# A change to a kernel

A Trainium2 kernel in raw Bass. Each change is traced through the code before it is run; then its result is given, and at the end why.

## The inputs

From the reference program:

~~~python
kernel_name = 'mk_macaron_d1_jaxref_r4_aebc8a'
_drawn_inputs = setup_inputs
def setup_inputs(seed: int=0):
    np.random.seed(seed)
    _w = jnp.asarray
    def _L0_attn_setup():
        import jax, jax.numpy as jnp
        import numpy as np
        NUM_HEADS = 16
        LN_EPS = 1e-05
        FEAT_EPS = 0.0001
        key = jax.random.key(seed)
        ks = jax.random.split(key, 4)
        B, L, D = (2, 512, 256)
        scale = 0.02
        return {'x': jax.random.normal(ks[0], (B, L, D), dtype=jnp.float32), 'Wqkv': jax.random.normal(ks[1], (3 * D, D), dtype=jnp.float32) * scale, 'bqkv': jnp.zeros((3 * D,), dtype=jnp.float32), 'Wout': jax.random.normal(ks[2], (D, D), dtype=jnp.float32) * scale, 'bout': jnp.zeros((D,), dtype=jnp.float32), 'gamma': jnp.ones((D,), dtype=jnp.float32), 'beta': jnp.zeros((D,), dtype=jnp.float32)}
    _L0_attn_in = _L0_attn_setup()
    def _L0_ffn_setup():
        import jax, jax.numpy as jnp
        import numpy as np
        BLOCK = 16
        _GRID = jnp.array([0.0, 0.5, 1.0, 1.5, 2.0, 3.0, 4.0, 6.0], dtype=jnp.float32)
        _MID = jnp.array([0.25, 0.75, 1.25, 1.75, 2.5, 3.5, 5.0], dtype=jnp.float32)
        def fp4_quant_dequant(x):
            shape = x.shape
            xb = x.reshape(shape[:-1] + (shape[-1] // BLOCK, BLOCK))
            scale = jnp.max(jnp.abs(xb), axis=-1, keepdims=True) / 6.0
            scale = jnp.maximum(scale, jnp.float32(1e-12))
            xn = xb / scale
            idx = jnp.searchsorted(_MID, jnp.abs(xn))
            q = _GRID[idx] * jnp.sign(xn) * scale
            return q.reshape(shape)
        def fp4_linear(x, w):
            xq = fp4_quant_dequant(x)
            wq = fp4_quant_dequant(w)
            return jnp.einsum('bsk,nk->bsn', xq, wq)
        key = jax.random.key(seed)
        k1, k2, k3, k4 = jax.random.split(key, 4)
        H, I = (256, 704)
        x = jax.random.normal(k1, (4, 1024, H), dtype=jnp.float32)
        w_gate = jax.random.normal(k2, (I, H), dtype=jnp.float32) * 0.02
        w_up = jax.random.normal(k3, (I, H), dtype=jnp.float32) * 0.02
        w_down = jax.random.normal(k4, (H, I), dtype=jnp.float32) * 0.02
        return {'x': x, 'w_gate': w_gate, 'w_up': w_up, 'w_down': w_down}
    _L0_ffn_in = _L0_ffn_setup()
    _d = {'L0_attn_x': _L0_attn_in['x'], 'L0_attn_Wqkv': _L0_attn_in['Wqkv'], 'L0_attn_bqkv': _L0_attn_in['bqkv'], 'L0_attn_Wout': _L0_attn_in['Wout'], 'L0_attn_bout': _L0_attn_in['bout'], 'L0_attn_gamma': _L0_attn_in['gamma'], 'L0_attn_beta': _L0_attn_in['beta'], 'L0_ffn_w_gate': _L0_ffn_in['w_gate'], 'L0_ffn_w_up': _L0_ffn_in['w_up'], 'L0_ffn_w_down': _L0_ffn_in['w_down']}
    _x0 = _d['L0_attn_x']
    _d['L0_attn_x'] = jax.random.normal(jax.random.fold_in(jax.random.key(seed), 1), (16, 1024, 256), dtype=_x0.dtype)
    del _x0
    return _d
def setup_inputs(seed=0):
    import zlib
    import numpy as np
    out = dict(_drawn_inputs(seed))
    spreads = {'L0_attn_bqkv': (0.0, 0.1),
     'L0_attn_bout': (0.0, 0.1),
     'L0_attn_gamma': (1.0, 0.2),
     'L0_attn_beta': (0.0, 0.1)}
    factors = {'L0_ffn_w_gate': 3.281, 'L0_ffn_w_up': 3.259, 'L0_ffn_w_down': 3.286}
    for name, (base, spread) in spreads.items():
        noise = np.random.default_rng([zlib.crc32(name.encode()), seed]).standard_normal(out[name].shape)
        drawn = base * np.exp(spread * noise) if base else spread * noise
        out[name] = jnp.asarray(drawn.astype(out[name].dtype))
    for name, factor in factors.items():
        out[name] = (out[name] * factor).astype(out[name].dtype)
    return out
~~~

## The kernel

This version passes the check below. Parts that the changes do not touch are left out, as marked.

~~~python
from contextlib import ExitStack
import concourse.bass as bass
from concourse import mybir
F32 = mybir.dt.float32
F16 = mybir.dt.float16
BF16 = mybir.dt.bfloat16
I16 = mybir.dt.int16
I32 = mybir.dt.int32
ALU = mybir.AluOpType
ACT = mybir.ActivationFunctionType
AXX = mybir.AxisListType.X
RMAX = bass.bass_isa.ReduceOp.max
P = 128
D = 256
DC = D // P
INNER = 704
WP = 88
WT = INNER // WP
BLK = 16
XB = D // BLK
HB = INNER // BLK
HEADS, E = 16, 16
LN_EPS = 1e-5
FEAT_EPS = 1e-4
# ... lines 25 to 32 left out
HLC = HL // P
HIC = -(-INNER // P)
# ... lines 35 to 41 left out
def column(ap, t):
    return ap[:, bass.ds(t, 1)]
def valid(t, n):
    return not isinstance(t, int) or 0 <= t < n
# ... lines 46 to 57 left out
def macaron(nc, x, wqkv, bqkv, wout, bout, gamma, beta, wg, wu, wd, out):
    B, L, _ = x.shape
    N = B * L // P
# ... lines 61 to 63 left out
    with ExitStack() as whole:
        def sem(name):
            return whole.enter_context(nc.semaphore(name))
        def sbuf(name, shape, dt=F32, scope=whole):
            return scope.enter_context(nc.sbuf_tensor(name, shape, dt))
        x_sb = sbuf("x_sb", [P, N, D])
# ... lines 70 to 73 left out
        unscale = sbuf("unscale", [P, 4])
        ident = sbuf("ident", [P, P])
        ident16 = sbuf("ident16", [P, P], F16)
        minus_half = sbuf("minus_half", [P, 1])
# ... lines 78 to 82 left out
        attn_added = sem("attn_added")
        ffn_sems = {n: sem("ffn_" + n) for n in FFN_SEMS}
        for half in range(2):
# ... lines 86 to 90 left out
def prepare_ffn(nc, sem, sbuf, x_sb, wg, wu, wd, wgu_hi, wgu_lo, wd_hi, wd_lo, unscale, ident, ident16, minus_half, eps, minus_one, offsets):
    NG = WT * XB
    ND = DC * HB
    with ExitStack() as scope:
        def sb(name, shape, dt=F32):
            return sbuf(name, shape, dt, scope)
        names = ("gate", "up", "down")
        rows = (WP, WP, P)
# ... lines 99 to 101 left out
        scale = [sb(f"scale_{n}", [r, b]) for n, r, b in zip(names, rows, nblk)]
# ... lines 103 to 118 left out
        ps = scope.enter_context(nc.psum_tensor("ps_prep", [P, 4, 1024], F16))
# ... lines 120 to 152 left out
            def then(ins):
                nonlocal n_step
                n_step += 1
                ins.then_inc(step, 1)
                dve.wait_ge(step, n_step)
# ... lines 158 to 193 left out
        def _(pe):
            pe.wait_ge(ident_done, 4)
            for s, (w, width, src, _) in enumerate(sets):
# ... lines 197 to 199 left out
                for j, a in enumerate(src):
                    last = nc.tensor.transpose(ps[:, s % 4, j * width:(j + 1) * width], a, ident16[:width, :width])
                last.then_inc(t_done, 1)
        @block.scalar
        def _(act):
            for w in range(3):
                act.wait_ge(val_ready, w + 1)
                if w < 2:
                    last = nc.scalar.activation(hi[w], value(w), ACT.Copy)
                else:
                    for a in (0, INNER):
                        last = nc.scalar.activation(hi[2][:, :, a:a + INNER], value(w), ACT.Copy)
# ... lines 212 to 224 left out
X_AHEAD = 4
W = INNER + D
def ffn(nc, S, sbuf, N, half, x_sb, x_t, out_t, wgu_hi, wgu_lo, wd_hi, wd_lo, unscale, minus_half, eps, minus_one, offsets,
        x_loaded, attn_added, stored):
    base, round_base = half * N, half * (N + X_AHEAD)
    AHEAD, BEHIND = 6, 6
    with ExitStack() as scope:
        def sb(name, shape, dt=F32):
            return sbuf(f"ffn{half}_{name}", shape, dt, scope)
        def pair(name, shape, dt=F32):
            return [sb(f"{name}{j}", shape, dt) for j in range(2)]
        def psum(name, shape, dt=F32):
            return scope.enter_context(nc.psum_tensor(f"ffn{half}_{name}", shape, dt))
# ... lines 238 to 242 left out
        scale = pair("scale", [P, W // BLK])
        y = sb("y", [P, W])
        quarter = sb("quarter", [P, W], I16)
        odd = sb("odd", [P, W], F16)
# ... lines 247 to 261 left out
        def ready(eng, name, t, k=1, per=1):
            eng.wait_ge(S[name], (t + base) * per + k)
        def freed(eng, name, t, bufs, per=1):
            before = t + base - bufs + 1
            if not (isinstance(before, int) and before <= 0):
                eng.wait_ge(S[name], before * per)
        def turned(eng, name, t, par):
            eng.wait_ge(S[name + ("_even", "_odd")[par]], (t + base - par) * 8 + 16)
# ... lines 270 to 274 left out
        def round_freed(eng, name, r, bufs):
            before = r + X_AHEAD + round_base - bufs + 1
# ... lines 277 to 285 left out
        def _(sp):
# ... lines 287 to 291 left out
            def step(i, par):
                tx, th, tl, to = i + 2, i - 2, i + 14, i - 6
# ... lines 294 to 316 left out
        def _(dve):
            def step(i, par):
                oth = 1 - par
                th, tx, ta = i, i + X_AHEAD, i - 4
# ... lines 321 to 336 left out
                    nc.vector.tensor_scalar(scale[par][:, at], amax[:, at], 1.0 / (6.0 * HALF_MIN), MIN_SCALE / HALF_MIN, ALU.mult, ALU.max).then_inc(S["scale"], 1)
# ... lines 338 to 349 left out
                if back:
# ... lines 351 to 355 left out
                    nc.vector.tensor_scalar(q[oth][:, back].bitcast(I16), odd[:, back].bitcast(I16), TO_CODE, TO_CODE, ALU.add, ALU.subtract).then_inc(S["q"], 1)
# ... lines 357 to 360 left out
                if valid(tx, N):
                    ready(dve, "x_scale_hi", tx)
                    nc.vector.tensor_tensor(x_scale_lo[par][:], scale[par][:, HB:], x_scale_hi[par][:], ALU.subtract).then_inc(S["x_scale_lo"], 1)
                if valid(th - 1, N):
                    ready(dve, "h_scale_hi", th - 1)
                    nc.vector.scalar_tensor_tensor(h_scale_lo[oth][:], scale[oth][:, 0:HB], h_rpow2[oth][:], h_scale_hi[oth][:], ALU.mult, ALU.subtract).then_inc(S["h_scale_lo"], 1)
# ... lines 367 to 370 left out
                if valid(th, N):
                    ready(dve, "h_pow2", th)
                    nc.vector.tensor_scalar(h_rpow2[par][:].bitcast(I32), h_pow2[par][:].bitcast(I32), -1.0, RPOW2_BITS, ALU.mult, ALU.add).then_inc(S["h_rpow2"], 1)
            pipeline(dve, step, N, AHEAD, BEHIND)
        @block.gpsimd
        def _(pool):
            def step(i, par):
                th, tx, ts = i - 2, i + 2, i + 5
                oth = 1 - par
                if valid(ts, N):
                    ready(pool, "var", ts)
                    freed(pool, "xn", ts, 2)
                    nc.gpsimd.tensor_tensor(rstd[oth][:], var[oth][:], eps[:], ALU.add).then_inc(S["var_eps"], 1)
                    ready(pool, "var_eps", ts)
                    nc.gpsimd.tensor_tensor(rstd[oth][:], rstd[oth][:], minus_half[:], ALU.pow).then_inc(S["rstd"], 1)
# ... lines 386 to 404 left out
        def _(act):
            def step(i, par):
                oth = 1 - par
                tg, ts, tm, tn = i, i - 1, i + 6, i + 5
                back = in_round(i - 1)
                if valid(tg, N):
                    ready(act, "gate_done", tg)
                    freed(act, "h", tg, 1)
                    nc.scalar.activation(silu[:], ps_gu[par][:, 0:INNER], ACT.Silu, scale=unscale[:, 0:1]).then_inc(S["silu"], 1)
                if back:
                    round_ready(act, "y", i - 1)
                    round_freed(act, "odd", i - 1, 1)
                    nc.scalar.activation(quarter[:, back], y[:, back], ACT.Identity, bias=offsets[:, 0:1], scale=4.0 / HALF_MIN).then_inc(S["quarter"], 1)
                if valid(tm, N):
                    if half == 0:
                        act.wait_ge(x_loaded, (tm + 1) * 16)
                    else:
                        act.wait_ge(attn_added, tm + 1)
                    freed(act, "shift", tm, 2)
                    nc.scalar.activation(scaled_x[:], x_sb[:, tm, :], ACT.Copy, scale=-1.0 / (16.0 * D), accum_out=neg_mean[par][:]).then_inc(S["neg_mean"], 1)
# ... lines 425 to 427 left out
                if valid(ts, N):
                    ready(act, "h_rpow2", ts)
                    freed(act, "h_split", ts, 2)
                    nc.scalar.activation(h_scale_hi[oth][:], scale[oth][:, 0:HB], ACT.Copy, scale=h_rpow2[oth][:]).then_inc(S["h_scale_hi"], 1)
                    nc.scalar.activation(column(h_unscale, ts), h_pow2[oth][:], ACT.Copy, scale=unscale[:, 2:3]).then_inc(S["h_unscale"], 1)
                if valid(tm, N):
                    nc.scalar.activation(squares[par][:], x_sb[:, tm, :], ACT.Square, bias=neg_mean[par][:], scale=1.0 / 16.0, accum_out=var[par][:]).then_inc(S["var"], 1)
# ... lines 435 to 437 left out
                if back:
                    round_ready(act, "quarter", i - 1)
                    round_freed(act, "q", i - 1, 1)
                    nc.scalar.activation(odd[:, back], quarter[:, back], ACT.Identity, bias=offsets[:, 1:2], scale=HALF_MIN / 4.0).then_inc(S["odd"], 1)
                if valid(tn, N):
                    nc.scalar.activation(hx[oth][:, INNER:], x_sb[:, tn, :], ACT.Identity, bias=shift[oth][:], scale=rstd[oth][:]).then_inc(S["xn"], 1)
            pipeline(act, step, N, AHEAD, BEHIND)
        @block.tensor
        def _(pe):
            def step(i, par):
                tg, td = i, i - 4
                if valid(tg, N):
# ... lines 450 to 452 left out
                    terms = [(c, wgu_hi, c % DC) for c in range(2 * DC)] + [(c, wgu_lo, c) for c in range(DC)]
                    for s, (a, b) in enumerate(GU_SLICES):
                        for n, (c, w, k) in enumerate(terms):
                            last = nc.tensor.matmul(ps_gu[par][:, a:b], xT[par][:, c, :], w[:, k, a:b], start=(n == 0), stop=(n == len(terms) - 1))
                        if s == 1:
                            last.then_inc(S["gate_done"], 1)
                    last.then_inc(S["up_done"], 1)
                if valid(td, N):
                    turned(pe, "hT", td, par)
                    freed(pe, "added", td, 1)
                    terms = [(c, wd_hi) for c in range(HLC)] + [(c, wd_lo) for c in range(HIC)]
                    for n, (c, w) in enumerate(terms):
                        last = nc.tensor.matmul(ps_down[:, 0:D], hT[par][:, c, :], w[:, c, :], start=(n == 0), stop=(n == len(terms) - 1))
# ... lines 466 to 472 stand in the diff
PAIRS = P // (2 * E)
VW = E + 1
def attention(nc, sem, sbuf, N, CH, x_sb, wqkv, bqkv, wout, bout, gamma, beta, ident, ident16, minus_half, minus_one, eps, ffn_added, attn_added):
    with ExitStack() as scope:
        def sb(name, shape, dt=F32, into=scope):
            return sbuf("attn_" + name, shape, dt, into)
        def pair(name, shape, dt=F32):
            return [sb(f"{name}{j}", shape, dt) for j in range(2)]
        def psum(name, shape, dt=F32, into=scope):
            return into.enter_context(nc.psum_tensor("attn_" + name, shape, dt))
        S = {n: sem("attn_" + n) for n in ATTN_SEMS}
        wqkv_hi = sb("wqkv_hi", [P, DC, 3 * D], F16)
        wqkv_lo = sb("wqkv_lo", [P, DC, 3 * D], F16)
        unscale = sb("unscale", [P, 2])
        wout_hi = sb("wout_hi", [P, DC, D], F16)
        wout_lo = sb("wout_lo", [P, DC, D], F16)
        o_scale = sb("o_scale", [P, 2])
        bqk3 = sb("bqk3", [P, 2 * D], BF16)
        one = sb("one", [P, 1])
        v_bias = sb("v_bias", [P, D])
        rows = sb("rows", [P, 3, D])
        causal = sb("causal", [P, SUB])
# ... lines 495 to 510 stand in the diff
        shift = pair("shift", [P, 1])
        xn = sb("xn", [P, D])
        x_hl = pair("x_hl", [P, 2 * D], F16)
# ... lines 514 to 525 stand in the diff
        den, rden = sb("den", [P, HEADS]), sb("rden", [P, HEADS])
        o = sb("o", [P, D])
        o_hl = pair("o_hl", [P, 2 * D], F16)
        oT = pair("oT", [P, 2 * DC, P], F16)
# ... lines 530 to 540 stand in the diff
        SET_UP = 5
        block = scope.enter_context(nc.Block())
        def ready(eng, name, t, k=1, per=1):
            eng.wait_ge(S[name], t * per + k)
        def freed(eng, name, t, bufs, per=1):
            before = t - bufs + 1
            if not (isinstance(before, int) and before <= 0):
# ... lines 548 to 554 stand in the diff
            return diag[:].rearrange("p c h -> p (c h)").unsqueeze(2).to_broadcast([P, HEADS, VW])
        def placed(eng, t, par):
            eng.wait_ge(S[("v_eo_even", "v_eo_odd")[par]], (t - par) * 32 + 64)
        def turned(eng, name, t, par):
            eng.wait_ge(S[name + ("_even", "_odd")[par]], (t - par) * 8 + 16)
        def turned_before(eng, name, t, par):
            if not (isinstance(t, int) and t < 2):
                turned(eng, name, t - 2, par)
        @block.sync
        def _(sp):
            def step(i, par):
                tx, tv, to, oth = i + 3, i + 1, i - 1, 1 - par
                even_odd = ("_even", "_odd")[oth]
                if valid(tv, N):
# ... lines 569 to 572 left out
                    for s in range(2):
                        for a in range(2):
                            sp.dma_start(v_eo[oth][half(a), s, a], v_nat[oth][half(s), a]).then_inc(S["v_eo" + even_odd], 16)
# ... lines 576 to 579 left out
                    sp.sem_inc(S["turn"], 1)
                    sp.dma_start_transpose(xT[oth][:], x_hl[oth][:]).then_inc(S["xT" + even_odd], 16)
                if valid(to, N):
                    ready(sp, "o_split", to)
                    sp.sem_inc(S["turn"], 1)
                    freed(sp, "proj_done", to, 2)
                    sp.sem_inc(S["turn"], 1)
                    sp.dma_start_transpose(oT[oth][:], o_hl[oth][:]).then_inc(S["oT" + even_odd], 16)
            sp.wait_ge(set_up, SET_UP)
            pipeline(sp, step, N, AHEAD, BEHIND, ATTN_TURN)
        @block.vector
# ... lines 591 to 638 stand in the diff
                    ready(dve, "den", tm)
                    nc.vector.reciprocal(rden[:], den[:]).then_inc(S["rden"], 1)
                    ready(dve, "rden", tm)
                    freed(dve, "o_split", tm, 1)
                    nc.vector.scalar_tensor_tensor(o[:].rearrange("p (h e) -> p h e", e=E), ps_num[:, :, 0:E], o_scale[:, 0:1],
# ... lines 644 to 651 stand in the diff
                    nc.vector.tensor_tensor(first[:], half_state(0), own_head(), ALU.mult).then_inc(S["kv_first"], 1)
                if valid(i, N) and not (isinstance(i, int) and i == N - 1):
                    freed(dve, "before", i, 1)
                    nc.vector.scalar_tensor_tensor(second[:], half_state(1), column(keep, i + 1), own_head(), ALU.mult, ALU.mult).then_inc(S["kv_second"], 1)
            dve.wait_ge(set_up, SET_UP)
            pipeline(dve, step, N, AHEAD, BEHIND, ATTN_TURN)
        @block.gpsimd
        def _(pool):
            nc.gpsimd.memset(before[0][:], 0.0).then_inc(set_up, 1)
            for j in range(2):
                nc.gpsimd.memset(v_nat[j][:], 1.0).then_inc(set_up, 1)
                nc.gpsimd.memset(v_eo[j][:], 0.0).then_inc(set_up, 1)
# ... lines 664 to 670 stand in the diff
                if valid(tn, N):
                    ready(pool, "stats", tn)
                    freed(pool, "xn", tn, 2)
                    nc.gpsimd.tensor_tensor(rstd[oth][:], mv[oth][:, 1:2], eps[:], ALU.add).then_inc(S["var"], 1)
                if valid(to, N):
                    ready(pool, "kv_first", to)
                    if not (isinstance(to, int) and to == 0):
                        pool.wait_ge(S["before"], to)
                    freed(pool, "num_done", to, 2)
                    nc.gpsimd.tensor_tensor(mid[oth][:], before[oth][:], first[:], ALU.add).then_inc(S["mid"], 1)
                if valid(i, N):
                    k = expo[par][:, DC:2 * DC, :].rearrange("p c (s t) -> p c s t", s=2)
                    nc.gpsimd.tensor_scalar(k_eo[par][:, :, :, 0, :], k, FEAT_EPS, even[:], ALU.add, ALU.mult).then_inc(S["k_even"], 1)
                    nc.gpsimd.tensor_scalar(k_eo[par][:, :, :, 1, :], k, FEAT_EPS, odd[:], ALU.add, ALU.mult).then_inc(S["k_odd"], 1)
                if valid(tn, N):
                    ready(pool, "var", tn)
                    nc.gpsimd.tensor_tensor(rstd[oth][:], rstd[oth][:], minus_half[:], ALU.pow).then_inc(S["rstd"], 1)
                if valid(tz, N):
                    ready(pool, "z_stats", tz)
                    if not (isinstance(tz, int) and tz < 2):
                        pool.wait_ge(attn_added, tz - 1)
# ... lines 692 to 705 stand in the diff
                if valid(to, N):
                    ready(pool, "o_hi", to)
                    nc.gpsimd.tensor_tensor(o_hl[oth][:, D:], o[:], o_hl[oth][:, 0:D], ALU.subtract).then_inc(S["o_split"], 1)
            pipeline(pool, step, N, AHEAD, BEHIND, ATTN_TURN)
        @block.scalar
        def _(act):
            def step(i, par):
# ... lines 713 to 736 stand in the diff
                    nc.scalar.activation(xn[:], x_sb[:, tn, :], ACT.Identity, bias=shift[oth][:], scale=rstd[oth][:]).then_inc(S["xn"], 1)
                    ready(act, "xn", tn)
                    turned_before(act, "xT", tn, oth)
                    nc.scalar.activation(x_hl[oth][:, 0:D], xn[:], ACT.Copy).then_inc(S["x_hi"], 1)
                if valid(to, N):
                    ready(act, "o_ready", to)
                    turned_before(act, "oT", to, oth)
                    nc.scalar.activation(o_hl[oth][:, 0:D], o[:], ACT.Copy).then_inc(S["o_hi"], 1)
            pipeline(act, step, N, AHEAD, BEHIND, ATTN_TURN)
        def three_terms(aT, hi, lo):
            return [(aT[:, c], w[:, c % DC]) for c, w in [(c, hi) for c in range(2 * DC)] + [(c, lo) for c in range(DC)]]
        @block.tensor
# ... lines 749 to 761 stand in the diff
                    terms = three_terms(xT[oth], wqkv_hi, wqkv_lo)
                    for col in range(2 * DC):
                        at = slice(col * P, (col + 1) * P)
                        nc.tensor.matmul(ps_qk[:, col, :], bqk3[:, at], ones3[:], start=True, stop=False)
# ... lines 766 to 774 stand in the diff
                if valid(tn, N):
                    ready(pe, "mid", tn)
                    if not (isinstance(tn, int) and tn == 0):
                        pe.wait_ge(S["before"], tn)
                    ready(pe, "q_feat", tn)
                    placed(pe, tn, oth)
                    ready(pe, "masked", tn)
                    freed(pe, "o_ready", tn, 1)
                    for c in range(DC):
# ... lines 784 to 803 stand in the diff
                    ready(pe, "v_nat", i)
                    freed(pe, "kv_first", i, 1)
                    if not (isinstance(i, int) and i == 0):
                        pe.wait_ge(S["kv_second"], i)
                    for c in range(DC):
                        for s in range(2):
                            own = v_nat[par][half(s), :, c * PAIRS:(c + 1) * PAIRS, :].rearrange("p a j w -> p j a w")
# ... lines 811 to 828 stand in the diff
        raw_qkv, raw_out = raw[:, 0:QT, :], raw[:, QT:, :]
        hi = sbuf("qkvo_hi", [P, QT + DC, D], F16, scope)
        lo = sbuf("qkvo_lo", [P, QT + DC, D], F16, scope)
        top, gtop, pow2, up2 = [sbuf("qkvo_" + n, [P, 2], F32, scope) for n in ("top", "gtop", "pow2", "up2")]
        v_top, o_up, o_down = [sbuf("qkvo_" + n, [P, 1], F32, scope) for n in ("v_top", "o_up", "o_down")]
        bqk_rows = sbuf("bqk_rows", [3, 2 * D], F32, scope)
        spare3 = sbuf("spare3", [3, 2, 2 * D], F32, scope)
# ... lines 836 to 848 stand in the diff
        def _(sp):
            sp.dma_start(raw_qkv, wqkv.rearrange("(t p) k -> p t k", p=P)).then_inc(loaded, 16)
            sp.dma_start(raw_out, wout.rearrange("(t p) k -> p t k", p=P)).then_inc(loaded, 16)
            sp.dma_start(bqk_rows[:], bqkv[0:2 * D].unsqueeze(0).to_broadcast([3, 2 * D])).then_inc(loaded, 16)
            for a in range(2):
                of_a = bqkv[2 * D:3 * D].rearrange("(j a e) -> a j e", a=2, e=E)[a]
                sp.dma_start(v_bias[:, a * P:(a + 1) * P].rearrange("p (j e) -> p j e", e=E), of_a.unsqueeze(0).to_broadcast([P, HEADS // 2, E])).then_inc(loaded, 16)
            for j, v in enumerate((bout, gamma, beta)):
                sp.dma_start(rows[:, j, :], v.unsqueeze(0).to_broadcast([P, D])).then_inc(loaded, 16)
        @block.gpsimd
        def _(pool):
            nc.gpsimd.memset(causal_all[:], 1.0).then_inc(filled, 1)
            nc.gpsimd.memset(diag[:], 1.0).then_inc(filled, 1)
            nc.gpsimd.memset(keep[:], 1.0).then_inc(filled, 1)
            nc.gpsimd.memset(feat_eps[:], FEAT_EPS).then_inc(done, 1)
            nc.gpsimd.memset(ones3[:], 1.0).then_inc(done, 1)
            nc.gpsimd.memset(bqk3[:], 0.0).then_inc(zero_rows, 1)
            nc.gpsimd.memset(bout3[:], 0.0).then_inc(zero_rows, 1)
            nc.gpsimd.memset(one[:], 1.0).then_inc(done, 1)
            pool.wait_ge(filled, 3)
            nc.gpsimd.affine_select(out=causal_all[:], in_=causal_all[:], compare_op=ALU.is_ge, fill=0.0, base=0,
                                    pattern=[[1, P]], channel_multiplier=-1).then_inc(causal_ready, 1)
            nc.gpsimd.affine_select(out=diag[:], in_=diag[:], compare_op=ALU.is_ge, fill=0.0, base=0,
                                    pattern=[[0, DC], [-E, 2 * PAIRS]], channel_multiplier=1).then_inc(chosen, 1)
            pool.wait_ge(chosen, 1)
            nc.gpsimd.affine_select(out=diag[:], in_=diag[:], compare_op=ALU.is_ge, fill=0.0, base=E - 1,
                                    pattern=[[0, DC], [E, 2 * PAIRS]], channel_multiplier=-1).then_inc(diag_ready, 1)
            nc.gpsimd.memset(keep[:].rearrange("p (b c) -> p b c", c=CH)[:, :, 0:1], 0.0).then_inc(done, 1)
# ... lines 877 to 879 left out
        def _(dve):
            n_step = 0
            def then(ins):
                nonlocal n_step
                n_step += 1
                ins.then_inc(step, 1)
                dve.wait_ge(step, n_step)
            dve.wait_ge(loaded, 16 * LOADS)
            parts = (slice(0, QT), slice(QT, QT + DC))
            for w, at in enumerate(parts):
                last = nc.vector.tensor_reduce(top[:, w:w + 1], raw[:, at, :].rearrange("p t k -> p (t k)"), AXX, ALU.max, apply_absolute_value=True)
            last.then_inc(top_ready, 1)
            then(nc.vector.tensor_reduce(v_top[:], v_bias[:], AXX, ALU.max, apply_absolute_value=True))
            dve.wait_ge(causal_ready, 1)
            for a in range(2):
                at = slice(a * SUB, (a + 1) * SUB)
# ... lines 896 to 905 stand in the diff
            then(nc.vector.tensor_scalar(pow2[:], gtop[:], 1e-30, None, ALU.max))
            then(nc.vector.scalar_tensor_tensor(o_down[:], pow2[:, 0:1], float(D), v_top[:], ALU.mult, ALU.add))
            for p2 in (pow2, o_down):
                then(nc.vector.tensor_scalar(p2[:].bitcast(I32), p2[:].bitcast(I32), EXP_MASK, None, ALU.bitwise_and))
            then(nc.vector.reciprocal(up2[:], pow2[:]))
            then(nc.vector.reciprocal(o_up[:], o_down[:]))
            then(nc.vector.tensor_scalar(unscale[:, 0:1], pow2[:, 0:1], 1.0 / WS, None, ALU.mult))
            nc.vector.tensor_scalar(unscale[:, 1:2], pow2[:, 0:1], -1.0 / WS, None, ALU.mult).then_inc(done, 1)
            nc.vector.tensor_scalar(o_scale[:, 0:1], o_up[:], WS, None, ALU.mult).then_inc(done, 1)
            then(nc.vector.tensor_scalar(o_down[:], o_down[:], 1.0 / WS, None, ALU.mult))
# ... lines 916 to 932 left out
            for w, at in enumerate(parts):
# ... lines 934 to 936 left out
                nc.vector.tensor_tensor(l, values, h, ALU.subtract).then_inc(split_ready, 1)
        sets = []
        for w, ts in enumerate((range(QT), range(QT, QT + DC))):
# ... lines 940 to 942 left out
        def _(pe):
            for n, (w, src, _, _) in enumerate(sets):
# ... lines 945 to 947 left out
                for c in range(DC):
                    last = nc.tensor.transpose(ps16[:, n % 4, c * P:(c + 1) * P], src[:, c * P:(c + 1) * P], ident16[:])
                last.then_inc(t_done, 1)
        @block.scalar
        def _(act):
            for n, (w, _, dst, col) in enumerate(sets):
                act.wait_ge(t_done, n + 1)
                for c in range(DC):
# ... lines 956 to 959 left out
                    last = nc.scalar.activation(cols, src, ACT.Copy)
                last.then_inc(t_copied, 1)
# ... lines 962 to 979 left out
~~~

## The check

Each version is built for the chip and then run in the instruction-level simulator with its race detector on. The run must end, and the outputs must be finite and agree with the reference within bounds. A version can fail by a data race, a semaphore race, a deadlock, NaN or inf, wrong values, a read of memory that it has not written, or a refusal by the build. The simulator fills memory that was never written with NaN and refuses most reads of bytes that still belong to an earlier tile.

## Change 1, to the kernel above

~~~diff
--- before.py
+++ after.py
@@ -466,7 +466,7 @@
                     last.then_inc(S["down_done"], 1)
             pipeline(pe, step, N, AHEAD, BEHIND)
 ATTN_SEMS = ("sums", "stats", "var", "rstd", "shift", "xn", "x_hi", "x_split", "turn", "xT_even", "xT_odd", "qk_done", "relu", "exp", "feat", "k_even", "k_odd",
-             "q_feat", "q_rows", "v_done", "v_nat", "v_eo_even", "v_eo_odd", "kT_done", "k_nat", "scores_done", "masked", "kv_done", "kv_first", "kv_second",
+             "q_feat", "v_done", "v_nat", "v_eo_even", "v_eo_odd", "kT_done", "k_nat", "scores_done", "masked", "kv_done", "kv_first", "kv_second",
              "mid", "before", "num_done", "den", "rden", "o_ready", "o_hi", "o_split", "oT_even", "oT_odd", "proj_done",
              "z_sums", "z_stats", "z_var", "z_rstd", "z_gamma", "x_beta")
 SUB = P // 2
@@ -495,16 +495,14 @@
         diag = sb("diag", [P, DC, 2 * PAIRS])
         even = sb("even", [P, 1])
         odd = sb("odd", [P, 1])
-        of_pair = sb("of_pair", [P, 2])
-        of_pair_eps = sb("of_pair_eps", [P, 2])
         z_eps = sb("z_eps", [P, 1])
         ones3 = sb("ones3", [P, P], BF16)
         bout3 = sb("bout3", [P, D], BF16)
         feat_eps = sb("feat_eps", [P, 1])
         keep = sb("keep", [P, N])
         prepare_attention(nc, sem, sbuf, N, CH, wqkv, bqkv, wout, bout, gamma, beta, ident, ident16, wqkv_hi, wqkv_lo, unscale, wout_hi, wout_lo, o_scale, bqk3, one,
-                          v_bias, rows, causal, diag, even, odd, of_pair, of_pair_eps, z_eps, ones3, bout3, feat_eps, keep)
-        AHEAD, BEHIND = 4, 4
+                          v_bias, rows, causal, diag, even, odd, z_eps, ones3, bout3, feat_eps, keep)
+        AHEAD, BEHIND = 4, 5
         bn6 = sb("bn6", [P, 6])
         mv = pair("mv", [P, 2])
         rstd = pair("rstd", [P, 1])
@@ -514,12 +512,11 @@
         xT = pair("xT", [P, 2 * DC, P], F16)
         expo = pair("expo", [P, 2 * DC, P])
         q_feat = pair("q_feat", [P, DC, P])
-        q_rows = pair("q_rows", [P, DC, 2, P])
         k_eo = pair("k_eo", [P, DC, 2, 2, SUB])
         k_nat = sb("k_nat", [P, D])
         v_nat = pair("v_nat", [P, 2, HEADS // 2, VW])
         v_eo = pair("v_eo", [P, 2, 2, HEADS // 2, VW])
-        scores = sb("scores", [P, 2, DC, 2, 2, SUB])
+        scores = sb("scores", [P, PAIRS, DC, 2, SUB])
         first, second = sb("first", [P, HEADS, VW]), sb("second", [P, HEADS, VW])
         mid = pair("mid", [P, HEADS, VW])
         before = pair("before", [P, HEADS, VW])
@@ -530,11 +527,9 @@
         z_bn6 = sb("z_bn6", [P, 6])
         z_mv = pair("z_mv", [P, 2])
         z_rstd = pair("z_rstd", [P, 1])
-        zg = sb("zg", [P, D])
-        ps_kT_v = psum("ps_kT_v", [P, 512])
+        zg = pair("zg", [P, D])
         ps_qk = psum("ps_qk", [P, 2 * DC, P])
-        ps_z = psum("ps_z", [P, 512])
-        ps_sc = psum("ps_sc", [P, 2, DC, 2, 2, SUB])
+        ps_sc = psum("ps_sc", [P, PAIRS, 2, DC * 2 * SUB])
         ps_num = psum("ps_num", [P, HEADS, VW])
         ps_kv = psum("ps_kv", [P, 2, 512])
         set_up = sem("attn_set_up")
@@ -548,7 +543,10 @@
                 eng.wait_ge(S[name], before * per)
         def half(s):
             return slice(s * SUB, (s + 1) * SUB)
-        ps_kT, ps_v = ps_kT_v[:, 0:D], ps_kT_v[:, D:2 * D]
+        def four(r):
+            return slice(r * 2 * E, (r + 1) * 2 * E)
+        ps_of_scores = ps_sc[:, :, 0, :].rearrange("p r (m q) -> p r m q", q=SUB)
+        ps_v, ps_kT, ps_z = [ps_sc[:, r, 1, :] for r in range(3)]
         def half_state(s):
             return ps_kv[:, s, 0:HEADS * VW].rearrange("p (h w) -> p h w", w=VW)
         def own_head():
@@ -591,48 +589,48 @@
         def _(dve):
             def step(i, par):
                 oth = 1 - par
-                ts, tf, tm, tz, ta = i + 4, i + 1, i - 1, i - 3, i - 4
-                if valid(tz, N):
-                    ready(dve, "proj_done", tz)
-                    freed(dve, "z_stats", tz, 1)
-                    freed(dve, "z_rstd", tz, 2)
-                    nc.vector.bn_stats(z_bn6[:], ps_z[:, 0:D]).then_inc(S["z_sums"], 1)
+                ts, tf, tm, tz, ta = i + 4, i + 1, i - 1, i - 3, i - 5
                 if valid(ts, N):
                     dve.wait_ge(ffn_added, ts + 1)
                     freed(dve, "stats", ts, 1)
                     freed(dve, "shift", ts, 2)
                     nc.vector.bn_stats(bn6[:], x_sb[:, ts, :]).then_inc(S["sums"], 1)
-                if valid(tz, N):
-                    ready(dve, "z_sums", tz)
+                if valid(ts, N):
+                    ready(dve, "sums", ts)
                 if valid(ta, N):
                     ready(dve, "x_beta", ta)
                     ready(dve, "z_rstd", ta)
                     ready(dve, "z_gamma", ta)
-                    nc.vector.scalar_tensor_tensor(x_sb[:, ta, :], zg[:], z_rstd[par][:], x_sb[:, ta, :], ALU.mult, ALU.add).then_inc(attn_added, 1)
+                    nc.vector.scalar_tensor_tensor(x_sb[:, ta, :], zg[oth][:], z_rstd[oth][:], x_sb[:, ta, :], ALU.mult, ALU.add).then_inc(attn_added, 1)
+                if valid(ts, N):
+                    nc.vector.bn_aggr(mv[par][:], bn6[:]).then_inc(S["stats"], 1)
+                if valid(i, N) and not (isinstance(i, int) and i == 0):
+                    ready(dve, "mid", tm)
+                    ready(dve, "kv_second", tm)
+                    freed(dve, "num_done", i, 2)
+                    nc.vector.scalar_tensor_tensor(before[par][:], mid[oth][:], column(keep, i), second[:], ALU.mult, ALU.add).then_inc(S["before"], 1)
                 if valid(tz, N):
-                    nc.vector.bn_aggr(z_mv[oth][:], z_bn6[:]).then_inc(S["z_stats"], 1)
-                if valid(ts, N):
-                    ready(dve, "sums", ts)
+                    ready(dve, "proj_done", tz)
+                    freed(dve, "z_stats", tz, 1)
+                    freed(dve, "z_rstd", tz, 2)
+                    nc.vector.bn_stats(z_bn6[:], ps_z).then_inc(S["z_sums"], 1)
+                if valid(tf, N):
+                    ready(dve, "exp", tf)
+                    nc.vector.scalar_tensor_tensor(expo[oth][:], ps_qk[:], unscale[:, 0:1], expo[oth][:], ALU.mult, ALU.max).then_inc(S["feat"], 1)
+                if valid(tz, N):
+                    ready(dve, "z_sums", tz)
                 if valid(tf, N):
                     ready(dve, "v_done", tf)
                     freed(dve, "kv_done", tf, 2)
                     if not (isinstance(tf, int) and tf < 2):
                         placed(dve, tf - 2, oth)
+                if valid(tf, N):
                     nc.vector.scalar_tensor_tensor(v_nat[oth][:].rearrange("p a j w -> p (a j) w")[:, :, 0:E], blocks(ps_v), unscale[:, 0:1], blocks(v_bias[:]),
                                                    ALU.mult, ALU.add).then_inc(S["v_nat"], 1)
-                if valid(ts, N):
-                    nc.vector.bn_aggr(mv[par][:], bn6[:]).then_inc(S["stats"], 1)
                 if valid(tz, N):
+                    nc.vector.bn_aggr(z_mv[oth][:], z_bn6[:]).then_inc(S["z_stats"], 1)
                     ready(dve, "z_stats", tz)
-                    nc.vector.scalar_tensor_tensor(zg[:], ps_z[:, 0:D], z_mv[oth][:, 0:1], rows[:, 1, :], ALU.subtract, ALU.mult).then_inc(S["z_gamma"], 1)
-                if valid(i, N) and not (isinstance(i, int) and i == 0):
-                    ready(dve, "mid", tm)
-                    ready(dve, "kv_second", tm)
-                    freed(dve, "num_done", i, 2)
-                    nc.vector.scalar_tensor_tensor(before[par][:], mid[oth][:], column(keep, i), second[:], ALU.mult, ALU.add).then_inc(S["before"], 1)
-                if valid(tf, N):
-                    ready(dve, "exp", tf)
-                    nc.vector.scalar_tensor_tensor(expo[oth][:], ps_qk[:], unscale[:, 0:1], expo[oth][:], ALU.mult, ALU.max).then_inc(S["feat"], 1)
+                    nc.vector.scalar_tensor_tensor(zg[oth][:], ps_z, z_mv[oth][:, 0:1], rows[:, 1, :], ALU.subtract, ALU.mult).then_inc(S["z_gamma"], 1)
                 if valid(tm, N):
                     ready(dve, "num_done", tm)
                     nc.vector.tensor_scalar(den[:], ps_num[:, :, E], 4.0 * FEAT_EPS, None, ALU.add).then_inc(S["den"], 1)
@@ -644,8 +642,8 @@
                                                    rden[:].unsqueeze(2).to_broadcast([P, HEADS, E]), ALU.mult, ALU.mult).then_inc(S["o_ready"], 1)
                 if valid(i, N):
                     ready(dve, "scores_done", i)
-                    nc.vector.tensor_tensor(scores[:].rearrange("p g c s j q -> p (g c s j) q"), ps_sc[:].rearrange("p g c s j q -> p (g c s j) q"),
-                                            causal[:].unsqueeze(1).to_broadcast([P, 4 * PAIRS, SUB]), ALU.mult).then_inc(S["masked"], 1)
+                    nc.vector.tensor_tensor(scores[:].rearrange("p r c s q -> p r (c s) q"), ps_of_scores,
+                                            causal[:].unsqueeze(1).unsqueeze(1).to_broadcast([P, PAIRS, DC * 2, SUB]), ALU.mult).then_inc(S["masked"], 1)
                 if valid(i, N):
                     ready(dve, "kv_done", i)
                     freed(dve, "mid", i, 1)
@@ -664,7 +662,7 @@
             pool.wait_ge(set_up, SET_UP)
             def step(i, par):
                 oth = 1 - par
-                tn, tb, to, tz = i + 3, i - 2, i - 1, i - 3
+                tn, tb, to, tz = i + 3, i - 2, i - 1, i - 4
                 if valid(i, N):
                     ready(pool, "feat", i)
                     freed(pool, "scores_done", i, 2)
@@ -692,14 +690,14 @@
                 if valid(tn, N):
                     ready(pool, "rstd", tn)
                 if valid(tz, N):
-                    nc.gpsimd.tensor_tensor(z_rstd[oth][:], z_mv[oth][:, 1:2], z_eps[:], ALU.add).then_inc(S["z_var"], 1)
+                    nc.gpsimd.tensor_tensor(z_rstd[par][:], z_mv[par][:, 1:2], z_eps[:], ALU.add).then_inc(S["z_var"], 1)
                 if valid(tn, N):
                     nc.gpsimd.tensor_scalar(shift[oth][:], mv[oth][:, 0:1], -1.0, rstd[oth][:], ALU.mult, ALU.mult).then_inc(S["shift"], 1)
                 if valid(tb, N):
                     nc.gpsimd.tensor_tensor(x_sb[:, tb, :], x_sb[:, tb, :], rows[:, 2, :], ALU.add).then_inc(S["x_beta"], 1)
                 if valid(tz, N):
                     ready(pool, "z_var", tz)
-                    nc.gpsimd.tensor_tensor(z_rstd[oth][:], z_rstd[oth][:], minus_half[:], ALU.pow).then_inc(S["z_rstd"], 1)
+                    nc.gpsimd.tensor_tensor(z_rstd[par][:], z_rstd[par][:], minus_half[:], ALU.pow).then_inc(S["z_rstd"], 1)
                 if valid(tn, N):
                     ready(pool, "x_hi", tn)
                     nc.gpsimd.tensor_tensor(x_hl[oth][:, D:], xn[:], x_hl[oth][:, 0:D], ALU.subtract).then_inc(S["x_split"], 1)
@@ -713,24 +711,21 @@
                 oth = 1 - par
                 tn, tf, to = i + 3, i + 1, i - 1
                 if valid(i, N):
-                    ready(act, "kT_done", i)
-                    freed(act, "kv_done", i, 1)
-                    nc.scalar.activation(k_nat[:], ps_kT, ACT.Identity, bias=feat_eps[:]).then_inc(S["k_nat"], 1)
-                if valid(i, N):
                     ready(act, "feat", i)
                     freed(act, "num_done", i, 2)
                     nc.scalar.activation(q_feat[par][:], expo[par][:, 0:DC, :], ACT.Identity, bias=feat_eps[:]).then_inc(S["q_feat"], 1)
-                    for j in range(2):
-                        last = nc.scalar.activation(q_rows[par][:, :, j, :], expo[par][:, 0:DC, :], ACT.Identity, bias=of_pair_eps[:, j:j + 1], scale=of_pair[:, j:j + 1])
-                    last.then_inc(S["q_rows"], 1)
                 if valid(tf, N):
                     ready(act, "qk_done", tf)
-                    freed(act, "q_rows", tf, 2)
+                    freed(act, "q_feat", tf, 2)
                     freed(act, "k_odd", tf, 2)
                     freed(act, "kT_done", tf, 2)
                     nc.scalar.activation(expo[oth][:], ps_qk[:], ACT.Relu, bias=one[:], scale=unscale[:, 1:2]).then_inc(S["relu"], 1)
                     ready(act, "relu", tf)
                     nc.scalar.activation(expo[oth][:], expo[oth][:], ACT.Exp, scale=-1.0).then_inc(S["exp"], 1)
+                if valid(i, N):
+                    ready(act, "kT_done", i)
+                    freed(act, "kv_done", i, 1)
+                    nc.scalar.activation(k_nat[:], ps_kT, ACT.Identity, bias=feat_eps[:]).then_inc(S["k_nat"], 1)
                 if valid(tn, N):
                     ready(act, "shift", tn)
                     freed(act, "x_split", tn, 1)
@@ -749,13 +744,7 @@
         def _(pe):
             def step(i, par):
                 oth = 1 - par
-                tf, tn, to = i + 1, i - 1, i - 2
-                if valid(i, N):
-                    ready(pe, "feat", i)
-                    ready(pe, "v_nat", i)
-                    for c in range(DC):
-                        last = nc.tensor.transpose(ps_kT[:, c * P:(c + 1) * P], expo[par][:, DC + c, :], ident[:])
-                    last.then_inc(S["kT_done"], 1)
+                tf, tn, to = i + 1, i - 1, i - 3
                 if valid(tf, N):
                     turned(pe, "xT", tf, oth)
                     freed(pe, "feat", tf, 1)
@@ -766,9 +755,24 @@
                         for n, (aT, w) in enumerate(terms):
                             last = nc.tensor.matmul(ps_qk[:, col, :], w[:, at], aT, start=False, stop=(n == len(terms) - 1))
                     last.then_inc(S["qk_done"], 1)
+                if valid(i, N):
+                    ready(pe, "feat", i)
+                    freed(pe, "masked", i, 1)
+                    for c in range(DC):
+                        last = nc.tensor.transpose(ps_kT[:, c * P:(c + 1) * P], expo[par][:, DC + c, :], ident[:])
+                    last.then_inc(S["kT_done"], 1)
+                if valid(to, N):
+                    turned(pe, "oT", to, oth)
+                    if not valid(i, N):
+                        pe.wait_ge(S["masked"], N)
+                    nc.tensor.matmul(ps_z, ones3[:], bout3[:], start=True, stop=False)
+                    z_terms = three_terms(oT[oth], wout_hi, wout_lo)
+                    for n, (aT, w) in enumerate(z_terms):
+                        last = nc.tensor.matmul(ps_z, aT, w, start=False, stop=(n == len(z_terms) - 1))
+                    last.then_inc(S["proj_done"], 1)
                 if valid(tf, N):
                     if valid(i, N):
-                        ready(pe, "k_nat", i)
+                        ready(pe, "v_nat", i)
                     for n, (aT, w) in enumerate(terms):
                         last = nc.tensor.matmul(ps_v, aT, w[:, 2 * D:3 * D], start=(n == 0), stop=(n == len(terms) - 1))
                     last.then_inc(S["v_done"], 1)
@@ -784,20 +788,26 @@
                         for s, st in enumerate((before, mid)):
                             nc.tensor.matmul(ps_num[half(s), c * 2 * PAIRS:(c + 1) * 2 * PAIRS, :], q_feat[oth][:, c, half(s)], st[oth][:, c * 2 * PAIRS:(c + 1) * 2 * PAIRS, :],
                                              start=True, stop=False, skip_group_check=True)
-                        for j in range(PAIRS):
-                            h = 2 * (c * PAIRS + j)
+                        for r in range(PAIRS):
+                            h = 2 * (c * PAIRS + r)
                             for s in range(2):
-                                last = nc.tensor.matmul(ps_num[half(s), h:h + 2, :], scores[:, j // 2, c, s, j % 2, :], v_eo[oth][:, s, :, c * PAIRS + j, :],
-                                                        start=False, stop=(j == PAIRS - 1), skip_group_check=True)
+                                last = nc.tensor.matmul(ps_num[half(s), h:h + 2, :], scores[:, r, c, s, :], v_eo[oth][:, s, :, c * PAIRS + r, :],
+                                                        start=False, stop=(r == PAIRS - 1), skip_group_check=True)
                     last.then_inc(S["num_done"], 1)
                 if valid(i, N):
                     ready(pe, "k_odd", i)
-                    ready(pe, "q_rows", i)
-                    freed(pe, "masked", i, 1)
+                    ready(pe, "q_feat", i)
+                    ready(pe, "k_nat", i)
+                    if valid(tf, N):
+                        ready(pe, "v_nat", tf)
+                    if valid(to, N):
+                        ready(pe, "z_gamma", to)
                     for c in range(DC):
                         for s in range(2):
-                            for g in range(2):
-                                last = nc.tensor.matmul(ps_sc[:, g, c, s], k_eo[par][half(g), c, s], q_rows[par][half(g), c, :, half(s)], start=True, stop=True)
+                            for a in range(2):
+                                for r in range(PAIRS):
+                                    last = nc.tensor.matmul(ps_sc[half(a), r, 0, (c * 2 + s) * SUB:(c * 2 + s + 1) * SUB], k_eo[par][four(r), c, s, a], q_feat[par][four(r), c, half(s)],
+                                                            start=True, stop=True)
                     last.then_inc(S["scores_done"], 1)
                 if valid(i, N):
                     ready(pe, "k_nat", i)
@@ -811,18 +821,10 @@
                             last = nc.tensor.matmul(half_state(s)[:, c * 2 * PAIRS:(c + 1) * 2 * PAIRS, :].rearrange("p (j a) w -> p j a w", a=2),
                                                     k_nat[half(s), c * P:(c + 1) * P], own, start=True, stop=True)
                     last.then_inc(S["kv_done"], 1)
-                if valid(to, N):
-                    turned(pe, "oT", to, par)
-                    freed(pe, "z_gamma", to, 1)
-                    nc.tensor.matmul(ps_z[:, 0:D], ones3[:], bout3[:], start=True, stop=False)
-                    terms = three_terms(oT[par], wout_hi, wout_lo)
-                    for n, (aT, w) in enumerate(terms):
-                        last = nc.tensor.matmul(ps_z[:, 0:D], aT, w, start=False, stop=(n == len(terms) - 1))
-                    last.then_inc(S["proj_done"], 1)
             pe.wait_ge(set_up, SET_UP)
             pipeline(pe, step, N, AHEAD, BEHIND, ATTN_TURN)
 def prepare_attention(nc, sem, sbuf, N, CH, wqkv, bqkv, wout, bout, gamma, beta, ident, ident16, wqkv_hi, wqkv_lo, unscale, wout_hi, wout_lo, o_scale, bqk3, one,
-                      v_bias, rows, causal, diag, even, odd, of_pair, of_pair_eps, z_eps, ones3, bout3, feat_eps, keep):
+                      v_bias, rows, causal, diag, even, odd, z_eps, ones3, bout3, feat_eps, keep):
     QT = 3 * DC
     with ExitStack() as scope:
         raw = sbuf("raw_qkvo", [P, QT + DC, D], F32, scope)
@@ -836,13 +838,12 @@
         part3 = sbuf("part3", [3, 2, 2 * D], BF16, scope)
         z_up, qk_up = sbuf("z_up", [P, 1], F32, scope), sbuf("qk_up", [P, 1], F32, scope)
         causal_all = sbuf("causal_all", [P, P], F32, scope)
-        in_pair = sbuf("in_pair", [P, PAIRS], F32, scope)
         ps16 = scope.enter_context(nc.psum_tensor("ps_prep2_16", [P, 4, 1024], F16))
         step, top_ready, gtop_ready, split_ready = sem("qkv_step"), sem("qkv_top"), sem("qkv_gtop"), sem("qkv_split")
         loaded, filled, chosen, done = sem("attn_w_loaded"), sem("attn_filled"), sem("attn_chosen"), sem("attn_consts")
         t_done, t_copied, diag_ready, even_ready = sem("attn_w_T"), sem("attn_w_copied"), sem("attn_diag"), sem("attn_even")
         zero_rows = sem("attn_zero_rows")
-        causal_ready, pair_ready = sem("attn_causal"), sem("attn_pairs")
+        causal_ready = sem("attn_causal")
         LOADS = 8
         block = scope.enter_context(nc.Block())
         @block.sync
@@ -896,10 +897,6 @@
                 nc.vector.tensor_copy(causal[at], causal_all[at, at]).then_inc(done, 1)
             dve.wait_ge(diag_ready, 1)
             nc.vector.tensor_reduce(even[:], diag[:].rearrange("p c (j a) -> p c a j", a=2)[:, 0, 0, :], AXX, ALU.max).then_inc(even_ready, 1)
-            nc.vector.tensor_reduce(in_pair[:], diag[:, 0, :].rearrange("p (j a) -> p j a", a=2), AXX, ALU.max).then_inc(pair_ready, 1)
-            dve.wait_ge(pair_ready, 1)
-            then(nc.vector.tensor_tensor(of_pair[:], in_pair[:, 0:2], in_pair[:, 2:4], ALU.add))
-            nc.vector.tensor_scalar(of_pair_eps[:], of_pair[:], FEAT_EPS, None, ALU.mult).then_inc(done, 1)
             dve.wait_ge(even_ready, 1)
             nc.vector.tensor_scalar(odd[:], even[:], -1.0, 1.0, ALU.mult, ALU.add).then_inc(done, 1)
             dve.wait_ge(gtop_ready, 1)
~~~

### Trace

1. The hunks in order.
 - `ATTN_SEMS` loses "q_rows".
 - `of_pair`, `of_pair_eps` and their arguments go, and `BEHIND` goes from 4 to 5.
 - `q_rows` goes; `scores` becomes `[P, PAIRS, DC, 2, SUB]`; `zg` becomes a pair.
 - `ps_kT_v` and `ps_z` go; `ps_sc` becomes `[P, PAIRS, 2, 256]`, with `ps_v`, `ps_kT`, `ps_z` as the second halves of r = 0, 1, 2.
 - Vector: reordered; `ta = i - 5`; new indices for `zg`, `z_rstd`; new mask shape.
 - Pool: `tz = i - 4`, `z_rstd[par]`, `z_mv[par]`.
 - Scalar: `q_rows` activations go, `k_nat` moves after `exp`.
 - Tensor: kT moves after qk, the projection moves up with `to = i - 3`, scores use 32-row slices and new waits.
 - `prepare_attention` loses `in_pair`, `pair_ready` and one `done` increment.

2. PSUM space. `PAIRS` = 128/32 = 4. `ps_sc` takes 4*2*256*4 = 8192 bytes, four banks. With `ps_qk` (1), `ps_num` (1088 bytes, within 1) and `ps_kv` (2) the sum is 8. The old layout was 1+1+1+2+1+2 = 8, and `ps_num` again starts after five banks. It fits. If `ps_qk` is bank 0, `ps_v` shares bank 1 with scores r=0, `ps_kT` bank 2, `ps_z` bank 3.

3. Are the removed names still used? Printed code no longer names `of_pair`, `in_pair` or `q_rows`. The wait on `done`, if there is one, stands in unprinted lines, so its count cannot be checked here.

4. Are the score matmuls legal and right? `k_eo[par][four(r), c, s, a]` is [32, 64] and `q_feat[par][four(r), c, half(s)]` is [32, 64]. Row starts are 0/32/64/96, and the output starts at partition 0 or 64. Row tile r writes only bank r+1, so different row tiles in this loop never share a bank. The output [64, 64] lands at `(c*2+s)*SUB`, matching `"p r (m q) -> p r m q"` and the `(c s)` order of `scores`. Partition half a holds the keys masked for head a, as `v_eo` expects. The mask operands are all [128, 4, 4, 64]. This holds.

5. Do the shared banks break accumulation? The Trainium skill's PSUM page says a first matmul clears the written bits of the whole bank in its quadrants. In tensor-engine order, `ps_v` and `ps_z` each run from `start` to `stop` with nothing in between, and scores are single `start=True, stop=True` matmuls. Only bits are cleared, so finished data remains.

6. Shared-bank reads in steady state. That page also says two engines in one bank and quadrant collide, so every tensor write to banks 1 to 4 must follow the Vector and Scalar reads there.
 - kT(i): `freed(pe, "masked", i, 1)` gives masked >= i, so the mask of i-1 is over; k_nat(i-1) was awaited a step earlier.
 - proj(i-3): it comes after that same masked wait.
 - v(i+1): `ready(pe, "v_nat", i)` covers the previous read of `ps_v`.
 - scores(i): waits k_nat(i), `ready(pe, "v_nat", tf)` and `ready(pe, "z_gamma", to)`, which cover banks 2, 1 and 3.

 At i=-1 only `tf` = 0 is valid, and nothing has read before. At i=3, to=0 is the first `ps_z` write. A middle trip i=50 writes `ps_z` for 47; z_gamma(46) was awaited by the scores of step 49. Steady state closes.

7. Is `ps_z` protected in the tail? The old `freed(pe, "z_gamma", to, 1)` stood in front of every projection. It is removed, and its replacement `ready(pe, "z_gamma", to)` is inside `if valid(i, N):`. So for i >= N nothing on the tensor engine waits on z_gamma. By hand:
 - Step N-1: scores wait z_gamma(N-4).
 - Step N: to = N-3 waits `turned` and `pe.wait_ge(S["masked"], N)`, then writes `ps_z`. Safe, since z_gamma(N-4) is covered. Then num(N-1) follows.
 - Step N+1: to = N-2 waits oT(N-2) and masked >= N, then writes `ps_z`. The readers to be finished are `bn_stats(z_bn6[:], ps_z)` and the `zg[oth]` write for N-3, which sit in Vector step N (`tz = i - 3`).
 - Step N+2: to = N-1 writes `ps_z`; the readers for N-2 sit in Vector step N+1.

8. Does another chain order step N+1?
 - masked >= N comes from Vector step N-1, before step N.
 - oT(N-2) comes from o_split(N-2), from o at `tm` = N-2, again Vector step N-1.
 - num(N-1) waits mid(N-1), which Pool issues after kv_first(N-1), the end of Vector step N-1; the `before`, q_feat, `v_eo` and o_ready(N-2) waits are no later.

 None reaches z_gamma(N-3). Vector step N itself starts these reads on proj_done(N-3), raised by the tensor engine just one projection earlier.

9. Does another chain order step N+2? oT(N-1) rests on o_split(N-1), from o at Vector step N. `freed(sp, "proj_done", to, 2)` there asks only for proj(N-3). The reads of `ps_z` for N-2 are in Vector step N+1. Nothing orders them before the write, and at step N+1 `tn` = N is invalid, so no num waits stand between the two projections. `pipeline` is not printed, but `ta = i - 5` forces the steps through N+4, so both tail writes are issued.

10. The Vector, Pool and Scalar re-indexing. z_mv is written at `tz = i-3`, index `oth`; Pool reads i-4 at `par`, the same buffer one step later. Vector `ta = i-5` has parity `oth`, matching `zg[oth]` and `z_rstd[oth]`. The `zg[oth]` write for i-3 follows the read for i-5 on the same engine, and `ready(dve, "z_stats", tz)` between them waits for a `bn_aggr` issued after that read. `freed(dve, "z_rstd", tz, 2)` asks for z_rstd(i-5), already awaited for `ta`. `q_feat` reuse is covered by num_done(i-2), which follows scores(i-2) on the tensor engine. `scores` is rewritten after `ready(dve, "num_done", tm)`.

11. Deadlock? Tensor step i wants z_gamma(i-3) and v_nat(i+1), from Vector step i, before Vector waits scores_done(i). Vector there needs proj_done(i-3), v_done(i+1), exp(i+1) and mid(i-1), all issued earlier or on engines not waiting for scores(i). The oT buffer wait needs proj(i-3), which uses oT from two steps back. No cycle appears.

12. Weighing. Steps 7 to 9 leave two tail writes of `ps_z` unordered with Vector reads of the same bytes and bank: proj(N-2) against the reads for N-3, and proj(N-1) against those for N-2. The missing order holds on every schedule, whatever the timing. Wrong values or a bank collision would be consequences of it. The one reservation is the unseen `pipeline` and `done` lines. The forecast is a data race on `ps_z` in the attention drain steps.

Verdict before the run: it fails with a data race (chance of passing: 10 in 100).

### Result

The version failed with a data race.

~~~text
PsumBankConflict: PSUM bank conflict (core 0): PE WRITE(attn_ps_sc) and the earlier DVE READ(attn_ps_sc) both use PSUM bank 3, partitions 0-31, and nothing orders them: the earlier instruction is DVE instruction #3677 and engine PE is only synchronized with DVE instructions through #3673.
Prior Instruction I-5295 : DVE TensorScalarPtr wait:S[attn_z_stats]>=126 out=[dt.float32@attn_zg1_set:[[256, 128], [1, 256]]] in=[dt.float32@attn_ps_sc_set+1280:[[2048, 128], [1, 256]], dt.float32@attn_z_mv1_set:[[2, 128], [1, 1]], dt.float32@attn_rows_set+256:[[768, 128], [1, 256]]] op0=AluOpType.subtract reverse0=False op1=AluOpType.mult reverse1=False apply_transpose=False is_tensor_scalar_addr=False is_scalar_tensor_tensor=True is_tensor_tensor_scan=False negate_second_output=False  update:S[attn_z_gamma]++1
Current Instruction I-8141 :  PE Matmult wait:S[attn_masked]>=128 out=[dt.float32@attn_ps_sc_set+1280:[[2048, 128], [1, 256]]] in=[dt.bfloat16@attn_bout3_set:[[256, 128], [1, 256]], dt.bfloat16@attn_ones3_set:[[128, 128], [1, 128]]] start_tensor_calc=True stop_tensor_calc=False tile_size=(128, 128) tile_position=(0, 0) 
~~~

## Trying a fix

Steps 7 and 8 found this fault: `z_stats` >= 126 marks the `zg` read for N-3 = 125, and PE's matmul behind `masked` >= 128 opens projection 126. Step 9 gives projection 127 the same gap. Both drain projections need `z_gamma` through the previous tile.

~~~diff
--- before.py
+++ after.py
@@ -766,4 +766,5 @@
                     if not valid(i, N):
                         pe.wait_ge(S["masked"], N)
+                        freed(pe, "z_gamma", to, 1)
                     nc.tensor.matmul(ps_z, ones3[:], bout3[:], start=True, stop=False)
                     z_terms = three_terms(oT[oth], wout_hi, wout_lo)
~~~

Drain projections 125, 126 and 127 now wait for `z_gamma` >= 125, 126 and 127, so both Vector reads of the previous `ps_z` precede each write. Vector raises those counts from projections and other tensor work already issued, so no cycle forms. No PSUM space or semaphore increment is added. What remains is a fault hidden in the last drain steps or the second `ffn`, which seems unlikely. Chance of passing: 90 in 100.

The patched version passed the check.

The run confirms that the drain projections were the fault and that no second one lay behind it for the simulator; the patched version was not run on a chip. The wait cures the fault and gives up no part of the change. For projection 125 it is spare, since step N-1's scores already wait for z_gamma(N-4). Projection 127's share was not tested alone.

## Why change 1 failed

A new tensor write to a PSUM bank has to follow the other engine's last read in the same bank and quadrant, through a wait at the write or an earlier wait that already covers that read. Before the change, `freed(pe, "z_gamma", to, 1)` stood before every projection, drain included. The simulator demands that order; the Trainium skill's PSUM page calls such an overlap a hardware error. On a chip the colliding read could mostly get wrong data.

The trace in hindsight. Step 7 decided it, and step 8 closed the other chains at Vector step N-1, which agrees with the message's last synchronized instruction. Step 2 assumed `ps_qk` in bank 0, and the bank that the message names fits that.

Steps 3 and 9 leaned on left-out lines, the `done` count and `pipeline`. The failing run shows that the first tail write is issued, and the patched version settles the `done` count for the simulator. Step 9's race, projection N-1 against the reads for N-2, was not in the message; the patched version orders it too, since its added wait runs in each drain step that projects.

To carry over. When a change replaces a buffer's reuse wait by one in another block of a software pipeline, compare the two blocks' validity guards and run the drain steps by hand, where the new wait may be skipped while the write still issues.
